# A change to a kernel

A Trainium2 kernel in raw Bass. Each change is traced through the code before it is run; then its result is given, and at the end why.

## The inputs

From the reference program:

~~~python
kernel_name = 'mk_xattn_ffn_d2_seqx_r8_b511b6'
~~~

The reference program's inputs, by name, type and shape:

~~~text
x: float32 [4, 256, 128]
ctx_1024: float32 [4, 512, 128]
mask_BxSxS2_bf1: bool [4, 256, 512]
mask_Bx1xSxS2_ik1: int32 [4, 1, 256, 512]
L0_xattn_Wq: float32 [128, 128]
L0_xattn_Wkv: float32 [128, 256]
L0_xattn_Wo: float32 [128, 128]
L0_ffn_W_r: float32 [128, 128]
L0_ffn_W_k: float32 [128, 128]
L0_ffn_W_v: float32 [128, 128]
L0_ffn_mu_r: float32 [128]
L0_ffn_mu_k: float32 [128]
L1_xattn_wQ_w: float32 [128, 128]
L1_xattn_wQ_b: float32 [128]
L1_xattn_wK_w: float32 [128, 128]
L1_xattn_wK_b: float32 [128]
L1_xattn_wV_w: float32 [128, 128]
L1_xattn_wV_b: float32 [128]
L1_xattn_wO_w: float32 [128, 128]
L1_xattn_wO_b: float32 [128]
L1_ffn_router_w: float32 [8, 128]
L1_ffn_gate_w: float32 [8, 352, 128]
L1_ffn_up_w: float32 [8, 352, 128]
L1_ffn_down_w: float32 [8, 128, 352]
~~~

## The kernel

This version passes the check below. Parts that the changes do not touch are left out, as marked.

~~~python
import concourse.bass as bass
from concourse import mybir
from contextlib import ExitStack
F32 = mybir.dt.float32
BF16 = mybir.dt.bfloat16
I32 = mybir.dt.int32
U32 = mybir.dt.uint32
ALU = mybir.AluOpType
ACT = mybir.ActivationFunctionType
AX_X = mybir.AxisListType.X
P = 128
B, SQ, SK, D = 4, 256, 512, 128
QT, KT = SQ // P, SK // P
TILES = B * QT
TOK = B * SQ
H0, D0 = 2, 64
H1, D1 = 16, 8
SPLIT = 3
ROWS = SPLIT * SPLIT * D1
GH = 4
GROUPS = H1 // GH
UNITS = B * GROUPS
MROWS = 2 * GH
R = MROWS + ROWS
TILE_ROWS = 64
MAX_AT = slice(TILE_ROWS, TILE_ROWS + MROWS)
LEADING = ((0, 0, 3), (24, 1, 3), (48, 2, 2), (TILE_ROWS + MROWS, 2, 1))
AGAIN = ((R, 0, 3), (R + 24, 1, 2), (R + 40, 2, 1))
PART_LOADS = len(LEADING + AGAIN)
E, I = 8, 352
ITILES = [(0, 128), (128, 128), (256, 96)]
HALF = P // 2
PHASE_BATCHES = (range(B // 2), range(B // 2, B))
PHASE_TOK = tuple(SQ * len(bs) for bs in PHASE_BATCHES)
PHASE_STEPS = tuple((E + (n - E) // HALF + 1) // 2 for n in PHASE_TOK)
PHASE_AT = (0, PHASE_STEPS[0])
STEPS = sum(PHASE_STEPS)
BIN_HALVES = tuple(n // HALF for n in PHASE_TOK)
BINS_ROWS = tuple(HALF * (E * n + 2 * k - n) for n, k in zip(BIN_HALVES, PHASE_STEPS))
EXPERT = 2 * I + 3 * D
STAGES = 7
STAGES_SOONER = 3
BIG = float(2 ** 32)
EPS = 1e-5
VW = D1 + 1
ROW = 2 * D + 1
NO_TOKEN = 1 << 20
YBUFS = 8
W_SIZES = [("Wq0", 128), ("Wk0", 128), ("Wv0", 128), ("Wo0", 256), ("Wr", 128), ("Wk", 128), ("Wv", 128),
           ("wQ", 128), ("wK", 128), ("wV", 128), ("wO", 128), ("router", E), ("mu_r", 1), ("mu_k", 1),
           ("bQ", 1), ("bK", 1), ("bV", 128), ("bO", 128)]
W_FIRST = 3 * 128
C_SIZES = [("ident", 128), ("tri", 128), ("rank8", 64), ("floor8", 64), ("thresholds", E * BIN_HALVES[0]), ("upto", 64), ("bins", QT * E),
           ("ids", TILES), ("row0", PHASE_STEPS[0]), ("slot_tile", 2 * PHASE_STEPS[0] * E)]
C_FIRST = 128
def columns(sizes):
    at, out = 0, {}
    for name, n in sizes:
        out[name] = (at, at + n)
        at += n
    return out, at
WCOL, WTOT = columns(W_SIZES)
CCOL, CTOT = columns(C_SIZES)
N0 = B * H0 * QT
SLOTS = N0 + 2
PLACE = {name: "A" for name in ("lnT", "q", "PV", "l2T", "rr", "vv", "l3T", "wO", "nT", "lg")}
PLACE |= {name: "M" for name in ("k0_", "wo", "kk", "fm", "oT", "pos", "Q")}
PLACE |= {name: "T" for name in ("v0_", "K", "V")}
MOVED = {}
AHEAD = 2
EARLY_AT = {"Q": 13, "parts": 13, "n0": -7, "q": -5, "k0_": -5, "PV": 5, "kk": 9, "wo": 6, "s2": 6, "n2": 7, "fm": 8, "n3": 12, "l2T": 8}
LATE_AT = {"k2": 9, "V": 4, "l3T": 12, "s0": -8, "rr": 9, "lnT": -6, "v0_": 2, "vv": 11, "s3": 11, "K": 3}
def beside0(offsets, extra):
    out = {u: list(extra.get(u, ())) for u in range(SLOTS)}
    for name, at in offsets.items():
        for b in range(AHEAD if at < 0 else 0, B):
            if 0 <= 4 * b + at < SLOTS:
                out[4 * b + at].append((name, b))
    return out
# ... lines 80 to 82 left out
FIRST_Q = {15: (0, 4), 16: (4, 8), 17: (8, 12)}
LEAD = 6
BINS_FILLED_AT = {(2, 0): 0, (8, 0): 1}
# ... lines 86 to 101 left out
ROWS_SOONER = PHASE_STEPS[0]
ROWS_IN_AT = {4: (8, 9), 5: (10,), 6: (11, 12), 7: (13,), 8: (14,), 9: (15,)}
def experts_parts():
    return [(s, part) for s in range(-2, STEPS + 1) for part in range(3)]
def phase_of(b):
    return b // len(PHASE_BATCHES[0])
def scores_at(u):
    return (u + 4, u + 5) if u % 2 == 0 and u + 4 < N0 else ()
def jobs_in_order():
    jobs = [("lnT0", "A"), ("k0_0", "M"), ("q0", "A")] + [(f"S{v}", f"S{v}") for v in range(4)]
    jobs += [("lnT1", "A"), ("k0_1", "M"), ("q1", "A")]
    for u in range(SLOTS):
        jobs += [(f"S{v}", f"S{v % 4}") for v in scores_at(u)]
        jobs += [(f"{n}{b}", PLACE[n]) for n, b in EARLY0[u] if n in PLACE]
        if u < N0:
            jobs.append((f"T{u}", f"T{u % 2}"))
        jobs += [(f"{n}{b}", PLACE[n].replace("T", f"T{(u + 1) % 2}")) for n, b in LATE0[u] if n in PLACE]
        jobs += [(f"QS{n}", f"S{n % 4}") for n in range(*FIRST_Q.get(u, (0, 0)))]
    jobs.append(("X0", "M"))
    for u in range(UNITS):
        for j in range(GH):
            if j == 0 and u >= 1:
                jobs.append((f"W{u - 1}", "A"))
            if j == 2 and u + 1 < UNITS:
                jobs.append((f"X{u + 1}", "M"))
            if j == 3 and u >= 1:
                jobs.append((f"O{u - 1}", "M"))
            jobs += [(f"{n}{b}", MOVED.get((n, b), PLACE[n])) for n, b in BESIDE1.get((u, j), []) if n in PLACE]
    jobs += [(f"W{UNITS - 1}", "A"), (f"O{UNITS - 1}", "M")]
    for at in experts_parts():
        jobs += [(f"{n}{b}", "M") for n, b in BESIDE2.get(at, []) if n in PLACE]
    return jobs
def placed(jobs):
    used, out = {}, {}
    for name, at in jobs:
        out[name] = (at, used.get(at, 0))
        used[at] = used.get(at, 0) + 1
    return out, used
JOBS, JOBS_AT = placed(jobs_in_order())
def norms_in_order():
    out = [("s0", 0), ("s0", 1)]
    for u in range(SLOTS):
        out += [n for n in EARLY0[u] + LATE0[u] if n[0] in ("s0", "s2", "s3")]
    for w in range(UNITS):
        for j in range(GH):
            out += [n for n in BESIDE1.get((w, j), []) if n[0] in ("s2", "s3", "s4")]
    return out + [n for at in experts_parts() for n in BESIDE2.get(at, []) if n[0] == "s4"]
NORM = {name: k + 1 for k, name in enumerate(norms_in_order())}
SCALED_BY_POOL = {("n3", 2), ("n2", 3), ("n3", 3), ("n4", 0), ("n4", 1), ("n4", 2)}
NORM_OF = {"n0": "s0", "n2": "s2", "n3": "s3", "n4": "s4"}
def build(nc, x_d, ctxT_d, m0_d, m1_d, m1k_d, w_d, moe_d, c_d, sel_d, out_d):
    scrK = nc.dram_tensor("k_parts_dram", (B, SPLIT, P, SK), BF16, kind="Internal").ap()
    scrQ = nc.dram_tensor("q_parts_dram", (B, SPLIT, P, SQ), BF16, kind="Internal").ap()
    bins_d = [nc.dram_tensor(f"binned{ph}_dram", (n, ROW), F32, kind="Internal").ap() for ph, n in enumerate(BINS_ROWS)]
    with ExitStack() as ctx:
        def sb(name, shape, dt=F32):
            return ctx.enter_context(nc.sbuf_tensor(name, shape, dt))[:]
        def sem(name):
            return ctx.enter_context(nc.semaphore(name))
        ps = ctx.enter_context(nc.psum_tensor("banks", [P, 8, 512], F32))[:]
        PLACES = {f"S{k}": ps[:, k, :] for k in range(4)} | {f"T{k}": ps[:, 4 + k, :] for k in range(2)}
        PLACES |= {"A": ps[:, 6, :], "M": ps[:, 7, :]}
        k_raw = sb("k_region", [P, 16384])
        q_raw = sb("q_region", [P, 8192])
        p_raw = sb("p_region", [P, 8192])
        c_raw = sb("ctx_region", [P, 2048])
        m0b = sb("mask0_bias", [P, TILES * SK], BF16)
        m1b = sb("mask1_bias", [P, TILES, SK], BF16)
        m1kb = sb("mask1_bias_by_key", [P, B * KT, SQ], BF16)
        v1 = sb("values1", [P, B * KT, H1, VW])
        junk = sb("scores_unused", [P, 2, SK], BF16)
        row = sb("token_rows", [P, TILES, ROW])
        lnT = sb("normed_T", [P, TOK])
# ... lines 175 to 180 left out
        mixed = sb("mixed_weights", [P, 4, P])
        ln2T = sb("normed2_T", [P, SQ + 1])
        kact = sb("key_act", [P, SQ])
        gate = sb("gate", [P, QT, D])
        fq = sb("some_key", [P, 2, SQ])
        ln3T = sb("normed3_T", [P, SQ])
        q_rest = sb("q_split_rest", [P, SQ])
        q_parts = sb("q_split_parts", [P, SPLIT, SQ], BF16)
        stats = sb("ln_stats", [P, TILES, 6])
        mv = sb("ln_mean_var", [P, TILES, 2])
# ... lines 191 to 200 left out
        def W(name):
            return w[:, WCOL[name][0]:WCOL[name][1]]
        def C(name):
            return cst[:, CCOL[name][0]:CCOL[name][1]]
        def x(t):
            return row[:, t, D:2 * D]
        def ln(t):
            return row[:, t, 0:D]
        ident = C("ident")
        kst = k_raw.bitcast(BF16)
        qst = q_raw.bitcast(BF16)
# ... lines 212 to 216 left out
        k_parts = q_raw[:, 6656:8192].bitcast(BF16).rearrange("p (r i n) -> p r i n", r=2, i=SPLIT)
        m1i = k_raw[:, 8192:12288].bitcast(I32).rearrange("p (t k) -> p t k", t=TILES)
        m1ki = k_raw[:, 12288:16384].bitcast(I32).rearrange("p (t k) -> p t k", t=B * KT)
        pr0 = p_raw[:, 0:4096].rearrange("p (r k) -> p r k", r=8)
        pt0 = p_raw[:, 4096:8192].rearrange("p (r h t q) -> p r h t q", r=2, h=H0, t=KT)
# ... lines 222 to 226 left out
        rt = m0b.bitcast(F32)[:, 1024:2048]
        moe_w = k_raw[:, 0:E * EXPERT]
        stage = k_raw[:, E * EXPERT:(E + STAGES) * EXPERT].rearrange("p (r n) -> p r n", r=STAGES)
        gin = q_raw[:, 0:STEPS * ROW].rearrange("p (s c) -> p s c", s=STEPS)
        ginT = q_raw[:, 4112:4368].rearrange("p (r q) -> p r q", r=2)
        hT = q_raw[:, 4368:5136].rearrange("p (r q) -> p r q", r=2)
        eg = q_raw[:, 5136:5840].rearrange("p (r q) -> p r q", r=2)
        hh = q_raw[:, 5840:6544].rearrange("p (r q) -> p r q", r=2)
        yo = q_raw[:, 6544:6544 + YBUFS * D].rearrange("p (r q) -> p r q", r=YBUFS)
        te = lambda c, b: rt[:, c + 16 * b:c + 16 * (b + 1)].rearrange("p (t e) -> p t e", e=E)
        hotB = rt[:, 320:352].bitcast(BF16)
# ... lines 238 to 242 left out
        ctx_in = [sem(f"ctx_in{b}") for b in range(B)]
        m0_in = [sem(f"m0_in{b}") for b in range(B)]
        m1_in, m1k_in = sem("m1_in"), sem("m1k_in")
        full = {k: sem(f"place_full_{k}") for k in PLACES}
        free = {k: sem(f"place_free_{k}") for k in PLACES}
        const_bf, tri_set, ones_set, mix_done, row0_set = sem("const_bf"), sem("tri_set"), sem("ones_set"), sem("mix_done"), sem("row0_set")
        ln0_done, ln2_done, ln3_done, ln4_done = sem("ln0_done"), sem("ln2_done"), sem("ln3_done"), sem("ln4_done")
        dve_step = sem("dve_step")
        half_set, var_ready, rstd_ready = sem("half_set"), sem("var_ready"), sem("rstd_ready")
        m0_conv, m1_conv, m1k_conv = sem("m0_conv"), sem("m1_conv"), sem("m1k_conv")
        exp0 = sem("exp0")
        k_part, k_split, k_wr = sem("k_part"), sem("k_split"), sem("k_wr")
        q_split, q_wr = sem("q_split"), sem("q_wr")
        k_in = [sem(f"k_in{b}") for b in range(B)]
        q_in = [sem(f"q_in{b}") for b in range(B)]
        kact_done = sem("kact_done")
        xb_done = sem("xb_done")
        vones = sem("values_ones")
        nm_hi, rd_done = sem("neg_max1_high"), sem("inv_sum1_done")
        sq_ready, sq_used = sem("score_q_ready"), sem("score_q_used")
        negmax1 = sem("negmax1")
        st_ready, exp1 = sem("score_k_ready"), sem("exp1")
        moe_w_in, blank_set, ids_set = sem("moe_w_in"), sem("blank_set"), sem("ids_set")
        bins_blank = [sem(f"bins_blank{ph}") for ph in range(2)]
        staged = [sem(f"staged{r}") for r in range(STAGES)]
# ... lines 268 to 276 left out
        def bank(job):
            return PLACES[JOBS[job][0]]
        def half(job):
            return bank(job)[:, 0:SQ]
        def claim(eng, job):
            k, before = JOBS[job]
            if before:
                eng.wait_ge(free[k], before)
        def arrived(eng, job):
            k, before = JOBS[job]
            eng.wait_ge(full[k], before + 1)
        def filled(ins, job):
            ins.then_inc(full[JOBS[job][0]], 1)
        def emptied(ins, job):
            ins.then_inc(free[JOBS[job][0]], 1)
        def copied(eng, job):
            k, before = JOBS[job]
            eng.wait_ge(free[k], before + 1)
        def pipeline(step, first=-2, end=STEPS + 1):
            for s in range(first, end):
                step(s, s % 2, lambda n: 0 <= n < STEPS)
        @block.sync
        def _(sp):
            def rows_of(b):
                return x_d.rearrange("(t p) c -> p t c", p=P)[:, QT * b:QT * (b + 1), :]
            def context(b):
                sp.dma_start(c_raw[:, b * SK:(b + 1) * SK], ctxT_d[:, b * SK:(b + 1) * SK]).then_inc(ctx_in[b], 16)
            sp.dma_start(row[:, 0:QT, D:2 * D], rows_of(0)).then_inc(x_in[0], 16)
            sp.dma_start(ident, c_d[:, 0:C_FIRST]).then_inc(ident_in, 16)
            sp.dma_start(w[:, 0:W_FIRST], w_d[:, 0:W_FIRST]).then_inc(w0_in, 16)
            context(0)
            for b in range(1, B):
                sp.dma_start(row[:, QT * b:QT * (b + 1), D:2 * D], rows_of(b)).then_inc(x_in[b], 16)
            context(1)
            sp.dma_start(w[:, W_FIRST:], w_d[:, W_FIRST:]).then_inc(w_in, 16)
            sp.dma_start(cst[:, C_FIRST:], c_d[:, C_FIRST:]).then_inc(c_in, 16)
            context(2)
            context(3)
            sp.dma_start(m1ki, m1k_d).then_inc(m1k_in, 16)
            sp.dma_start(m1i, m1_d).then_inc(m1_in, 16)
            def keys_out(b):
                sp.wait_ge(k_split, b + 1)
                sp.dma_start(scrK[b].rearrange("i p n -> p i n"), k_parts[:, b % 2, :, :]).then_inc(k_wr, 16)
            def keys_back(b):
                sp.wait_ge(k_wr, 16 * (b + 1))
                sp.dma_start(k_raw[MAX_AT, b * 4096:(b + 1) * 4096].rearrange("p (u n) -> p u n", u=GROUPS),
                             sel_d[0:MROWS, :].unsqueeze(1).broadcast_to([MROWS, GROUPS, GH * SK // 2])).then_inc(k_in[b], 16)
                for at, i, n in LEADING + AGAIN:
                    sp.dma_start(kst[at:at + n * D1, b * H1 * SK:(b + 1) * H1 * SK],
                                 scrK[b, i].rearrange("(d h) n -> d (h n)", h=H1).unsqueeze(0)
                                 .broadcast_to([n, D1, H1 * SK])).then_inc(k_in[b], 16)
            def queries_out(b):
                sp.dma_start(q_raw[MAX_AT, b * 2048:(b + 1) * 2048].rearrange("p (u n) -> p u n", u=2),
                             sel_d[MROWS:2 * MROWS, :].unsqueeze(1).broadcast_to([MROWS, 2, 1024])).then_inc(q_in[b], 16)
                sp.wait_ge(q_split, b + 1)
                sp.dma_start(scrQ[b].rearrange("j p n -> p j n"), q_parts).then_inc(q_wr, 16)
                sp.wait_ge(q_wr, 16 * (b + 1))
                for at, i, n in LEADING + AGAIN:
                    first = at == TILE_ROWS + MROWS and SPLIT - 1
                    sp.dma_start(qst[at:at + n * D1, b * H1 * SQ:(b + 1) * H1 * SQ],
                                 scrQ[b, first:first + n].rearrange("j (d h) n -> (j d) (h n)", h=H1)).then_inc(q_in[b], 16)
            keys_out(0)
            keys_back(0)
            keys_out(1)
            keys_back(1)
            keys_out(2)
            arrived(sp, f"S{N0 - 1}")
            sp.wait_ge(m0_conv, TILES - QT)
            queries_out(0)
            keys_out(3)
            sp.wait_ge(m1_conv, B)
            keys_back(2)
            arrived(sp, f"PV{B - 1}")
# ... lines 350 to 353 left out
            queries_out(3)
            sp.wait_ge(st_ready, 2 * GROUPS * GH)
            sp.dma_start(moe_w[:, 0:7 * EXPERT], moe_d[:, 0:7 * EXPERT]).then_inc(moe_w_in, 16)
            sp.wait_ge(st_ready, 3 * GROUPS * GH)
            sp.dma_start(moe_w[:, 7 * EXPERT:], moe_d[:, 7 * EXPERT:]).then_inc(moe_w_in, 16)
            second = {}
            def whose(ph, steps):
                lo = PHASE_STEPS[ph] + steps[0] - PHASE_AT[ph]
                _, r = nc.values_load_multi_w_load_instructions(experts[ph][:, lo:lo + len(steps)], engines=[sp.engine], min_val=0,
                                                                max_val=E - 1,
                                                                skip_runtime_bounds_check_because="the table is clamped to it")
                for k, s in enumerate(steps):
                    second[s] = r[k]
            def weights_in(s):
                if s >= STAGES:
                    sp.wait_ge(y_ready, s - STAGES + 1)
                sp.dma_start(stage[:, s % STAGES, :], moe_d[:, bass.ds(second[s] * EXPERT, EXPERT)]).then_inc(staged[s % STAGES], 16)
# ... lines 371 to 384 left out
            for r in range(YBUFS):
                sp.wait_ge(out_done[r], 16 * len(range(r, STEPS, YBUFS)))
        @block.gpsimd
        def _(pool):
            g = nc.gpsimd
            def inverse_root(what, b):
                pool.wait_ge(var_ready, NORM[what, b])
                ts = slice(QT * b, QT * (b + 1))
                g.tensor_tensor(rstd[:, ts], veps[:, ts], mhalf[:, ts], ALU.pow).then_inc(rstd_ready, 1)
                kind = {"s2": "n2", "s3": "n3", "s4": "n4"}.get(what)
                if (kind, b) in SCALED_BY_POOL:
                    pool.wait_ge(rstd_ready, NORM[what, b])
                    for t in range(QT * b, QT * (b + 1)):
                        last = g.tensor_scalar(ln(t), x(t), mv[:, t, 0:1], rstd[:, t:t + 1], ALU.subtract, ALU.mult)
                    last.then_inc({"n2": ln2_done, "n3": ln3_done, "n4": ln4_done}[kind], 1)
            def mask0(t):
                c = slice(t * SK, (t + 1) * SK)
                pool.wait_ge(m0_in[t // QT], 16)
                g.tensor_scalar(m0b[:, c], m0u[:, c], 1.0, -3.4e38, ALU.subtract, ALU.mult).then_inc(m0_conv, 1)
            def split_keys(b):
                f, p = k_rest, k_parts[:, b % 2]
                copied(pool, f"K{b}")
                if b >= 2:
                    pool.wait_ge(k_wr, 16 * (b - 1))
                g.tensor_copy(p[:, 0, :], f).then_inc(k_part, 1)
                pool.wait_ge(k_part, 3 * b + 1)
                g.tensor_tensor(f, f, p[:, 0, :], ALU.subtract).then_inc(k_part, 1)
                pool.wait_ge(k_part, 3 * b + 2)
                g.tensor_copy(p[:, 1, :], f).then_inc(k_part, 1)
                pool.wait_ge(k_part, 3 * b + 3)
                g.tensor_tensor(p[:, 2, :], f, p[:, 1, :], ALU.subtract).then_inc(k_split, 1)
            def output_bias(b):
                pool.wait_ge(w_in, 16)
                pool.wait_ge(ln3_done, b + 1)
                xs = row[:, QT * b:QT * (b + 1), D:2 * D]
                g.tensor_tensor(xs, xs, W("bO").unsqueeze(1).broadcast_to([P, QT, D]), ALU.add).then_inc(xb_done, 1)
            g.memset(mhalf, -0.5).then_inc(half_set, 1)
            g.memset(ln2T[:, 0:1], 0.0).then_inc(row0_set, 1)
            g.memset(onesB, 1.0).then_inc(ones_set, 1)
            pool.wait_ge(half_set, 1)
            inverse_root("s0", 0)
            g.memset(v1[:, :, :, D1], 1.0).then_inc(vones, 1)
            pool.wait_ge(ident_in, 16)
            g.tensor_copy(identB, ident).then_inc(const_bf, 1)
            inverse_root("s0", 1)
# ... lines 430 to 432 left out
            mask0(4)
            pool.wait_ge(c_in, 16)
            g.tensor_copy(triB, C("tri")).then_inc(tri_set, 1)
            g.tensor_copy(binsB, C("bins")).then_inc(tri_set, 1)
# ... lines 437 to 460 left out
            def scatter(b):
                pool.wait_ge(ln4_done, b + 1)
                pool.wait_ge(slot_done, b + 1)
                pool.wait_ge(bins_blank[phase_of(b)], 16)
                for t in range(QT * b, QT * (b + 1)):
                    g.indirect_dma_start(bins_d[phase_of(b)], bass.IndirectOffsetOnAxis(ap=slot_u[:, t:t + 1], axis=0),
                                         row[:, t, :], None).then_inc(scattered, 16)
            def rows_in(s):
                ph = 0 if s < PHASE_AT[1] else 1
                pool.wait_ge(rows_done, 2 * (ph + 1))
                pool.wait_ge(scattered, 16 * QT * (PHASE_BATCHES[ph][-1] + 1))
                g.indirect_dma_start(gin[:, s, :], None, bins_d[ph], bass.IndirectOffsetOnAxis(ap=row_at[:, s:s + 1], axis=0))\
                    .then_inc(gin_in[s], 16)
            pool.wait_ge(ids_set, 1)
            for b in PHASE_BATCHES[0]:
                inverse_root("s4", b)
# ... lines 477 to 483 left out
            def step(s, par, there):
# ... lines 485 to 491 left out
                if there(s - 1):
                    pool.wait_ge(gin_in[s - 1], 16)
                    pool.wait_ge(y_copied, s)
                    g.indirect_dma_start(out_d, bass.IndirectOffsetOnAxis(ap=gin[:, s - 1, 2 * D:ROW].bitcast(U32), axis=0),
                                         yo[:, (s - 1) % YBUFS, :], None, bounds_check=TOK - 1, oob_is_err=False)\
# ... lines 497 to 499 left out
        def _(act):
            a = nc.scalar
            def masks_in(b):
                act.dma_start(m0u[:, b * QT * SK:(b + 1) * QT * SK], m0_d[:, b * QT * SK:(b + 1) * QT * SK]).then_inc(m0_in[b], 16)
            def tokens(b):
                return slice(b * SQ, (b + 1) * SQ)
            def beside(kind, b):
                job = f"{kind}{b}"
                if kind == "lnT":
                    arrived(act, job)
                    emptied(a.activation(lnT[:, tokens(b)], half(job), ACT.Copy), job)
                if kind == "q":
                    arrived(act, job)
                    emptied(a.activation(q0T[:, tokens(b)], half(job), ACT.Copy, scale=-float(D0) ** -0.5), job)
                if kind == "k0_":
                    arrived(act, job)
                    emptied(a.activation(k0T[:, b * SK:(b + 1) * SK], bank(job), ACT.Copy), job)
                if kind == "v0_":
                    arrived(act, job)
                    emptied(a.activation(v0[:, b * KT:(b + 1) * KT, :], bank(job).rearrange("p (t c) -> p t c", t=KT), ACT.Copy), job)
                if kind == "K":
                    arrived(act, job)
                    if b >= 1:
                        act.wait_ge(k_split, b)
                    emptied(a.activation(k_rest, bank(job), ACT.Identity, bias=W("bK")), job)
                if kind == "l2T":
                    arrived(act, job)
                    act.wait_ge(row0_set, 1)
                    emptied(a.activation(ln2T[:, 1:SQ + 1], half(job), ACT.Copy), job)
                if kind == "PV":
                    arrived(act, job)
                    emptied(a.activation(lnT[:, tokens(b)], half(job), ACT.Copy), job)
                if kind == "kk":
                    arrived(act, job)
                    if b >= 1:
                        arrived(act, f"vv{b - 1}")
                    emptied(a.activation(kact, half(job), ACT.Relu), job)
                if kind == "rr":
                    arrived(act, job)
                    emptied(a.activation(gate, half(job).rearrange("p (t c) -> p t c", t=QT), ACT.Tanh, scale=0.5), job)
                if kind == "l3T":
                    arrived(act, job)
                    emptied(a.activation(ln3T, half(job), ACT.Copy), job)
                if kind == "oT":
                    arrived(act, job)
                    emptied(a.activation(lnT[:, tokens(b)], half(job), ACT.Copy), job)
                if kind == "nT":
                    arrived(act, job)
                    emptied(a.activation(n3T[:, tokens(b)], half(job), ACT.Copy), job)
            for b in range(B):
                masks_in(b)
            def weights0(u):
                copied(act, f"S{u}")
                a.activation(pr0[:, u % 8, :], pr0[:, u % 8, :], ACT.Exp, bias=mn0[:, u:u + 1], scale=-1.0,
                             accum_out=den0[:, u:u + 1]).then_inc(exp0, 1)
            def weights0_by_key(u):
                b, q, h = u // 4, u // 2 % 2, u % 2
                arrived(act, f"T{u}")
                if b >= 2:
                    arrived(act, f"PV{b - 2}")
                emptied(a.activation(pt0[:, b % 2, h, :, q * P:(q + 1) * P], bank(f"T{u}").rearrange("p (t q) -> p t q", t=KT),
                                     ACT.Copy), f"T{u}")
# ... lines 562 to 573 left out
            def minus_max_rows(u):
                arrived(act, f"X{u}")
                src = half(f"X{u}")[:, 0:P].bitcast(BF16)[MAX_AT, :]
                dst = qst[MAX_AT, u * GH * SQ:(u + 1) * GH * SQ].rearrange("p (j q) -> p j q", j=GH)
                emptied(a.activation(dst, src.unsqueeze(1).broadcast_to([MROWS, GH, SQ]), ACT.Copy), f"X{u}")
            def copy_out(u):
                arrived(act, f"W{u}")
                if u >= 2:
                    arrived(act, f"O{u - 2}")
                emptied(a.activation(osb[:, u % 2, :], half(f"W{u}"), ACT.Copy), f"W{u}")
            def exps(u, j):
                n = 4 * u + j
                act.wait_ge(st_ready, n + 1)
                if j == 0 and u >= 2:
                    arrived(act, f"W{u - 2}")
                c = 2 * (j % 2)
                a.activation(pt[:, u % 2, j, :, :].rearrange("p (c t) q -> p c (t q)", c=2), ps[:, c:c + 2, :],
                             ACT.Exp, scale=float(D1) ** -0.5).then_inc(exp1, 1)
            minus_max_rows(0)
            for u in range(UNITS):
                for j in range(GH):
                    if j == 2 and u >= 1:
                        copy_out(u - 1)
                    if (u, j) in BINS_FILLED_AT:
                        ph = BINS_FILLED_AT[u, j]
                        act.wait_ge(blank_set, 2)
                        act.dma_start(bins_d[ph].rearrange("(s p) c -> p s c", p=P),
                                      blank.unsqueeze(1).broadcast_to([P, BINS_ROWS[ph] // P, ROW])).then_inc(bins_blank[ph], 16)
                    exps(u, j)
                    if j == 2 and u + 1 < UNITS:
# ... lines 604 to 634 left out
        def _(dve):
            v = nc.vector
            steps = [0]
            def chain(ins):
                steps[0] += 1
                ins.then_inc(dve_step, 1)
                dve.wait_ge(dve_step, steps[0])
            def layer_stats(ts):
                for t in ts:
                    last = v.bn_stats(stats[:, t, :], x(t))
                chain(last)
                for t in ts:
                    last = v.bn_aggr(mv[:, t, :], stats[:, t, :])
                chain(last)
                return v.tensor_scalar(veps[:, ts[0]:ts[-1] + 1], mv[:, ts[0]:ts[-1] + 1, 1], EPS, None, ALU.add)
            def layer_scale(what, b, done):
                dve.wait_ge(rstd_ready, NORM[NORM_OF[what], b])
                for t in range(QT * b, QT * (b + 1)):
                    last = v.tensor_scalar(ln(t), x(t), mv[:, t, 0:1], rstd[:, t:t + 1], ALU.subtract, ALU.mult)
                last.then_inc(done, 1)
            def beside(kind, b):
# ... lines 656 to 700 left out
                if kind in ("s2", "s3", "s4"):
                    layer_stats(ts).then_inc(var_ready, 1)
                if kind == "n3" and (kind, b) not in SCALED_BY_POOL:
                    layer_scale("n3", b, ln3_done)
                if kind == "c1":
# ... lines 706 to 711 left out
                    v.tensor_scalar(m1kb[:, ks, :], m1ki[:, ks, :], 0.0, -BIG, ALU.is_equal, ALU.mult).then_inc(m1k_conv, 1)
                if kind == "fm":
                    arrived(dve, job)
                    emptied(v.tensor_scalar(fq[:, b % 2, :], half(job), -float(SK) * BIG, None, ALU.is_gt), job)
                    copied(dve, job)
                if kind == "Q":
                    arrived(dve, job)
                    ins = v.scalar_tensor_tensor(q_rest, half(job), W("bQ"), fq[:, b % 2, :], ALU.add, ALU.mult)
                    emptied(ins, job)
                    copied(dve, job)
                if kind == "parts":
                    if b >= 1:
                        dve.wait_ge(q_wr, 16 * b)
                    chain(v.tensor_copy(q_parts[:, 0, :], q_rest))
                    chain(v.tensor_tensor(q_rest, q_rest, q_parts[:, 0, :], ALU.subtract))
                    chain(v.tensor_copy(q_parts[:, 1, :], q_rest))
                    v.tensor_tensor(q_parts[:, 2, :], q_rest, q_parts[:, 1, :], ALU.subtract).then_inc(q_split, 1)
                if kind == "wO":
                    dve.wait_ge(xb_done, b + 1)
                    arrived(dve, job)
                    xs = row[:, QT * b:QT * (b + 1), D:2 * D]
                    ins = v.tensor_tensor(xs, xs, half(job).rearrange("p (t c) -> p t c", t=QT), ALU.add)
                    emptied(ins, job)
                    copied(dve, job)
                if kind == "n4" and (kind, b) not in SCALED_BY_POOL:
                    layer_scale("n4", b, ln4_done)
                if kind == "hot":
# ... lines 739 to 745 left out
            def per_tile(c, b):
                return rt[:, c + QT * b:c + QT * (b + 1)]
            def alongside(ins):
                steps[0] += 1
                ins.then_inc(dve_step, 1)
# ... lines 751 to 785 left out
            def table_ends(ph):
                n = BIN_HALVES[ph]
                upto = rt[:, 912:976].rearrange("p (e j) -> p e j", e=E)
                chain(v.reduce_sum(ntile, flags.rearrange("p (e j) -> p e j", e=E), AX_X))
                alongside(v.tensor_scalar(spare, ntile, -1.0, float(n), ALU.mult, ALU.add))
                chain(v.tensor_tensor(upto, ntile.unsqueeze(1).broadcast_to([P, E, E]), C("upto").rearrange("p (e j) -> p e j", e=E), ALU.mult))
                chain(v.reduce_sum(tend, upto, AX_X))
# ... lines 793 to 808 left out
            def masked_min(u):
                b, q = u // 4, u // 2 % 2
                t = QT * b + q
                arrived(dve, f"S{u}")
                if t >= QT:
                    dve.wait_ge(m0_conv, t - QT + 1)
                if u >= 8:
                    arrived(dve, f"T{u - 8}")
                ins = v.tensor_tensor_reduce(out=pr0[:, u % 8, :], in0=bank(f"S{u}"), in1=m0b[:, t * SK:(t + 1) * SK], scale=1.0,
                                             scalar=float("3e38"), op0=ALU.add, op1=ALU.min, accum_out=mn0[:, u:u + 1])
                emptied(ins, f"S{u}")
            def maximum(u, j, q, scores):
                return v.tensor_tensor_reduce(out=junk[:, q, :], in0=scores, in1=m1b[:, QT * (u // 4) + q, :],
                                              scale=1.0, scalar=-3e38, op0=ALU.add, op1=ALU.max,
                                              accum_out=mx1[:, u % 2, q, j:j + 1])
            def first_maximum(n):
                u, j, q = n // 8, n % 8 // 2, n % 2
                arrived(dve, f"QS{n}")
                dve.wait_ge(m1_conv, 1)
                if n >= 2:
                    copied(dve, f"QS{n - 2}")
                emptied(maximum(u, j, q, bank(f"QS{n}")), f"QS{n}")
                if n % 8 == 7:
                    for k in range(n - 3, n + 1):
                        copied(dve, f"QS{k}")
                    minus_maximum(u)
            def minus_maximum(u):
                par = u % 2
                if u >= 2:
                    arrived(dve, f"X{u - 2}")
                v.tensor_scalar(nm1[:, par, :, 0, :], mx1[:, par, :, :], -1.0, None, ALU.mult).then_inc(nm_hi, 1)
                dve.wait_ge(nm_hi, u + 1)
                v.scalar_tensor_tensor(nm1[:, par, :, 1, :], mx1[:, par, :, :], -1.0, nm1[:, par, :, 0, :],
                                       ALU.mult, ALU.subtract).then_inc(negmax1, 1)
# ... lines 843 to 860 left out
            def maxima(h):
                u, j = h // GH, h % GH
                if u % 4 == 0:
                    dve.wait_ge(m1_conv, u // 4 + 1)
                for q in range(QT):
                    dve.wait_ge(sq_ready, 2 * (h - LEAD) + q + 1)
                    maximum(u, j, q, ps[:, 4 + q, :]).then_inc(sq_used, 1)
            def normalise(u):
                par, b, grp = u % 2, u // 4, u % 4
                arrived(dve, f"O{u}")
                src = half(f"O{u}").rearrange("p (q j c) -> p q j c", q=QT, j=GH)
                v.reciprocal(rden[:, par, :, :], src[:, :, :, D1]).then_inc(rd_done, 1)
                dve.wait_ge(rd_done, u + 1)
                dst = otok[:, QT * b:QT * (b + 1), grp * 32:(grp + 1) * 32].rearrange("p q (j d) -> p q j d", j=GH)
                emptied(v.tensor_tensor(dst, src[:, :, :, 0:D1], rden[:, par, :, :].unsqueeze(3).broadcast_to([P, QT, GH, D1]),
                                        ALU.mult), f"O{u}")
# ... lines 877 to 916 left out
        def _(pe):
            m = nc.tensor
            def transposes(job, src, n):
                for t in range(n):
                    last = m.transpose(bank(job)[:, t * P:(t + 1) * P], src(t), ident)
                filled(last, job)
            def by_token(job, src, weight):
                for t in range(QT):
                    last = m.matmul(bank(job)[:, t * P:(t + 1) * P], src(t), W(weight), start=True, stop=True)
                filled(last, job)
            def at(b, t):
                return slice(b * SQ + t * P, b * SQ + (t + 1) * P)
            def context(b):
                pe.wait_ge(ctx_in[b], 16)
                return c_raw[:, b * SK:(b + 1) * SK]
            def values(job, b, weight):
                cx = context(b)
                for t in range(KT):
                    last = m.matmul(bank(job)[:, t * P:(t + 1) * P], cx[:, t * P:(t + 1) * P], W(weight), start=True, stop=True)
                filled(last, job)
            def beside(kind, b):
# ... lines 938 to 1015 left out
                if kind == "pos":
# ... lines 1017 to 1023 left out
                    for t in before:
                        n = min(QT, QT * (b + 1) - 1 - t)
                        last = m.matmul(out[:, (QT - n) * E:].rearrange("p (t e) -> p t e", e=E), onesB,
                                        hotB[:, t * E:(t + 1) * E].unsqueeze(1).broadcast_to([P, n, E]), start=False, stop=t == before[-1],
                                        skip_group_check=True)
                    if b == PHASE_BATCHES[ph][-1]:
# ... lines 1030 to 1034 left out
            def scores0(u):
                b, q, h = u // 4, u // 2 % 2, u % 2
                job = f"S{u}"
                claim(pe, job)
                copied(pe, f"q{b}")
                copied(pe, f"k0_{b}")
                r = slice(D0 * h, D0 * (h + 1))
                filled(m.matmul(bank(job), q0T[r, at(b, q)], k0T[r, b * SK:(b + 1) * SK], start=True, stop=True), job)
            def score_q(u, j, q, out):
                r = slice(TILE_ROWS * q, TILE_ROWS * (q + 1))
                return m.matmul(out, qst[r, (u * GH + j) * SQ + q * P:(u * GH + j) * SQ + (q + 1) * P],
                                kst[r, (u * GH + j) * SK:(u * GH + j + 1) * SK], start=True, stop=True)
            def batch_in(b):
                pe.wait_ge(k_in[b], 16 * (1 + PART_LOADS))
                pe.wait_ge(q_in[b], 16 * (1 + PART_LOADS))
            pe.wait_ge(ident_in, 16)
            pe.wait_ge(const_bf, 1)
            beside("lnT", 0)
            pe.wait_ge(w0_in, 16)
            beside("k0_", 0)
            beside("q", 0)
            for u in range(4):
                scores0(u)
            for kind in ("lnT", "k0_", "q"):
                beside(kind, 1)
            for u in range(SLOTS):
                for n in scores_at(u):
# ... lines 1062 to 1075 left out
            def scores_q(h):
                u, j = h // GH, h % GH
                if u % 4 == 0 and j == 0:
                    batch_in(u // 4)
                for q in range(QT):
                    if h > LEAD:
                        pe.wait_ge(sq_used, 2 * (h - LEAD))
                    else:
                        copied(pe, ("K", "V")[q] + str(B - 1))
                    score_q(u, j, q, ps[:, 4 + q, :]).then_inc(sq_ready, 1)
            def scores_k(u, j):
                b, n = u // 4, 4 * u + j
                if j == 0:
                    copied(pe, f"X{u}")
                if u % 4 == 0 and j == 0:
                    pe.wait_ge(m1k_conv, b + 1)
                if n >= 2:
                    pe.wait_ge(exp1, n - 1)
                else:
                    for c in range(2):
                        copied(pe, f"QS{2 * LEAD - 4 + 2 * n + c}")
                first = 2 * (j % 2)
                for c in range(2):
                    for half in range(2):
                        r = slice(64 * half, 64 * (half + 1))
                        o = slice(64 * (half ^ c), 64 * ((half ^ c) + 1))
                        m.matmul(ps[o, first + c, :], identB[r, r], m1kb[r, b * KT + 2 * c:b * KT + 2 * c + 2, :].rearrange("p t q -> p (t q)"),
                                 start=True, stop=False, skip_group_check=True)
                for c in range(2):
                    for t in range(2):
                        k = (u * GH + j) * SK + (2 * c + t) * P
                        last = m.matmul(ps[:, first + c, t * SQ:(t + 1) * SQ], kst[0:R, k:k + P],
                                        qst[0:R, (u * GH + j) * SQ:(u * GH + j + 1) * SQ], start=False, stop=True, skip_group_check=True)
                last.then_inc(st_ready, 1)
            def weigh(u, half_of_keys):
                b = u // 4
                if half_of_keys == 0:
                    claim(pe, f"W{u}")
                    pe.wait_ge(exp1, 4 * (u + 1))
                    if u % 4 == 0:
                        copied(pe, f"V{b}")
                for t in range(2 * half_of_keys, 2 * half_of_keys + 2):
                    for j in range(GH):
                        last = m.matmul(half(f"W{u}")[32 * j:32 * j + VW, :], v1[:, b * KT + t, u % 4 * GH + j, :], pt[:, u % 2, j, t, :],
                                        start=t == 0, stop=t == KT - 1)
                if half_of_keys == 1:
                    filled(last, f"W{u}")
            def turn_max(u):
                claim(pe, f"X{u}")
                pe.wait_ge(negmax1, u + 1)
                out = half(f"X{u}")[:, 0:P].bitcast(BF16)
                for q in range(QT):
                    last = m.transpose(out[MAX_AT, q * P:(q + 1) * P], nm1[:, u % 2, q, :, :].rearrange("p a j -> p (a j)"), identB)
                filled(last, f"X{u}")
            def turn_out(u):
                claim(pe, f"O{u}")
                copied(pe, f"W{u}")
                transposes(f"O{u}", lambda q: osb[:, u % 2, q * P:(q + 1) * P], QT)
            turn_max(0)
            for u in range(UNITS):
                for j in range(GH):
                    if GH * u + j + LEAD < GH * UNITS:
                        scores_q(GH * u + j + LEAD)
                    scores_k(u, j)
                    if j == 0 and u >= 1:
                        weigh(u - 1, 0)
                    if j == 1 and u >= 1:
                        weigh(u - 1, 1)
                    if j == 2 and u + 1 < UNITS:
                        turn_max(u + 1)
                    if j == 3 and u >= 1:
                        turn_out(u - 1)
                    for kind, b in BESIDE1.get((u, j), []):
                        beside(kind, b)
            pe.wait_ge(moe_w_in, 32)
            expert = []
            def load_expert(s):
                ph = s // PHASE_AT[1] if s < STEPS else 1
                ph = min(ph, 1)
                pe.wait_ge(experts_done, ph + 1)
                n = s - PHASE_AT[ph]
                _, r = nc.values_load_multi_w_load_instructions(experts[ph][:, n:n + 1], engines=[pe.engine], min_val=0, max_val=E - 1,
                                                                skip_runtime_bounds_check_because="the table is clamped to it")
                expert.append(r[0])
            def half_weights(s, r, c, n):
                if r == 0:
                    return moe_w[:, bass.ds(expert[s] * EXPERT + c, n)]
                return stage[:, s % STAGES, c:c + n]
            def step(s, par, there):
                nxt = par ^ 1
                if there(s + 1):
# ... lines 1167 to 1171 left out
                    for k in range(2):
                        first, second = (half_weights(s + 1, r, k * I, I) for r in range(2))
                        m.matmul(ps[0:HALF, 4 + k - 2 * nxt, 0:I], ginT[:, nxt, 0:HALF], first, start=True, stop=True)
                        last = m.matmul(ps[HALF:P, 4 + k - 2 * nxt, 0:I], ginT[:, nxt, HALF:P], second, start=True, stop=True)
                    last.then_inc(gu_ready, 1)
# ... lines 1177 to 1211 left out
def kernel(**inputs):
# ... lines 1213 to 1216 left out
    def by_dim(t):
        return t.reshape(t.shape[0], H1, D1).transpose(0, 2, 1).reshape(t.shape[0], D)
    def col(t):
        return t.reshape(D, 1)
# ... lines 1221 to 1236 left out
    def put(name, value):
        const[:, CCOL[name][0]:CCOL[name][1]] = np.asarray(value, np.float32).reshape(-1, CCOL[name][1] - CCOL[name][0])
# ... lines 1239 to 1241 left out
    put("rank8", np.tile(E - e, TILES))
    put("floor8", np.tile(0.5 * (e == E - 1), TILES))
    put("thresholds", np.tile(HALF * np.arange(BIN_HALVES[0]), E))
    put("upto", e[None, :] <= e[:, None])
    put("bins", np.tile(PHASE_TOK[0] // P * e, QT))
# ... lines 1247 to 1253 left out
    def rows(t):
        return np.ascontiguousarray(t.reshape(TILES, P, SK).transpose(1, 0, 2)).reshape(P, TILES * SK)
# ... lines 1256 to 1258 left out
    for n, (at, size) in enumerate(ITILES):
# ... lines 1260 to 1276 left out
    args = [nc.dram_tensor(k, t.shape, mybir.dt.from_np(t.dtype), kind="ExternalInput").ap() for k, t in arrays.items()]
    out = nc.dram_tensor("out_dram", (TOK, D), F32, kind="ExternalOutput").ap()
# ... lines 1279 to 1282 left out
~~~

## The check

Each version is built for the chip and then run in the instruction-level simulator with its race detector on. The run must end, and the outputs must be finite and agree with the reference within bounds. A version can fail by a data race, a semaphore race, a deadlock, NaN or inf, wrong values, a read of memory that it has not written, or a refusal by the build. The simulator fills memory that was never written with NaN and refuses most reads of bytes that still belong to an earlier tile.

## Change 1, to the kernel above

~~~diff
--- before.py
+++ after.py
@@ -24,9 +24,8 @@
 R = MROWS + ROWS
 TILE_ROWS = 64
 MAX_AT = slice(TILE_ROWS, TILE_ROWS + MROWS)
-LEADING = ((0, 0, 3), (24, 1, 3), (48, 2, 2), (TILE_ROWS + MROWS, 2, 1))
-AGAIN = ((R, 0, 3), (R + 24, 1, 2), (R + 40, 2, 1))
-PART_LOADS = len(LEADING + AGAIN)
+KEY_BLOCKS, SELECT_AT = 2 * SPLIT + 1, 2
+QUERY_BLOCKS, ZEROS_AT = 2 * P // (2 * D1), (8, 13)
 E, I = 8, 352
 ITILES = [(0, 128), (128, 128), (256, 96)]
 HALF = P // 2
@@ -120,7 +119,7 @@
     jobs.append(("X0", "M"))
     for u in range(UNITS):
         for j in range(GH):
-            if j == 0 and u >= 1:
+            if j == 1 and u >= 1:
                 jobs.append((f"W{u - 1}", "A"))
             if j == 2 and u + 1 < UNITS:
                 jobs.append((f"X{u + 1}", "M"))
@@ -150,8 +149,8 @@
 SCALED_BY_POOL = {("n3", 2), ("n2", 3), ("n3", 3), ("n4", 0), ("n4", 1), ("n4", 2)}
 NORM_OF = {"n0": "s0", "n2": "s2", "n3": "s3", "n4": "s4"}
 def build(nc, x_d, ctxT_d, m0_d, m1_d, m1k_d, w_d, moe_d, c_d, sel_d, out_d):
-    scrK = nc.dram_tensor("k_parts_dram", (B, SPLIT, P, SK), BF16, kind="Internal").ap()
-    scrQ = nc.dram_tensor("q_parts_dram", (B, SPLIT, P, SQ), BF16, kind="Internal").ap()
+    scrK = nc.dram_tensor("k_parts_dram", (B, KEY_BLOCKS, P, SK), BF16, kind="Internal").ap()
+    scrQ = nc.dram_tensor("q_parts_dram", (B, QUERY_BLOCKS, P, SQ), BF16, kind="Internal").ap()
     bins_d = [nc.dram_tensor(f"binned{ph}_dram", (n, ROW), F32, kind="Internal").ap() for ph, n in enumerate(BINS_ROWS)]
     with ExitStack() as ctx:
         def sb(name, shape, dt=F32):
@@ -252,6 +251,7 @@
         m0_conv, m1_conv, m1k_conv = sem("m0_conv"), sem("m1_conv"), sem("m1k_conv")
         exp0 = sem("exp0")
         k_part, k_split, k_wr = sem("k_part"), sem("k_split"), sem("k_wr")
+        fixed_wr = sem("fixed_wr")
         q_split, q_wr = sem("q_split"), sem("q_wr")
         k_in = [sem(f"k_in{b}") for b in range(B)]
         q_in = [sem(f"q_in{b}") for b in range(B)]
@@ -316,25 +316,34 @@
             sp.dma_start(m1i, m1_d).then_inc(m1_in, 16)
             def keys_out(b):
                 sp.wait_ge(k_split, b + 1)
-                sp.dma_start(scrK[b].rearrange("i p n -> p i n"), k_parts[:, b % 2, :, :]).then_inc(k_wr, 16)
+                for at, i, n in ((0, 0, 2), (SELECT_AT + 1, 2, 1), (SELECT_AT + 2, 0, SPLIT)):
+                    sp.dma_start(scrK[b, at:at + n].rearrange("i p n -> p i n"), k_parts[:, b % 2, i:i + n, :]).then_inc(k_wr, 16)
             def keys_back(b):
-                sp.wait_ge(k_wr, 16 * (b + 1))
-                sp.dma_start(k_raw[MAX_AT, b * 4096:(b + 1) * 4096].rearrange("p (u n) -> p u n", u=GROUPS),
-                             sel_d[0:MROWS, :].unsqueeze(1).broadcast_to([MROWS, GROUPS, GH * SK // 2])).then_inc(k_in[b], 16)
-                for at, i, n in LEADING + AGAIN:
-                    sp.dma_start(kst[at:at + n * D1, b * H1 * SK:(b + 1) * H1 * SK],
-                                 scrK[b, i].rearrange("(d h) n -> d (h n)", h=H1).unsqueeze(0)
-                                 .broadcast_to([n, D1, H1 * SK])).then_inc(k_in[b], 16)
+                sp.wait_ge(k_wr, 48 * (b + 1))
+                sp.wait_ge(fixed_wr, 16 * (b + 1))
+                for at, i, n in ((0, SELECT_AT + 2, SPLIT), (2 * SPLIT * D1, 0, SELECT_AT + 3)):
+                    sp.dma_start(kst[at:at + 2 * n * D1, b * H1 * SK:(b + 1) * H1 * SK],
+                                 scrK[b, i:i + n].rearrange("i (d h) n -> (i d) (h n)", h=H1).unsqueeze(0)
+                                 .broadcast_to([2, n * D1, H1 * SK])).then_inc(k_in[b], 16)
             def queries_out(b):
-                sp.dma_start(q_raw[MAX_AT, b * 2048:(b + 1) * 2048].rearrange("p (u n) -> p u n", u=2),
-                             sel_d[MROWS:2 * MROWS, :].unsqueeze(1).broadcast_to([MROWS, 2, 1024])).then_inc(q_in[b], 16)
+                every_other = [scrQ[b, at:at + 6].rearrange("(i t) p n -> t p i n", t=2) for at in (6, 10)]
                 sp.wait_ge(q_split, b + 1)
-                sp.dma_start(scrQ[b].rearrange("j p n -> p j n"), q_parts).then_inc(q_wr, 16)
-                sp.wait_ge(q_wr, 16 * (b + 1))
-                for at, i, n in LEADING + AGAIN:
-                    first = at == TILE_ROWS + MROWS and SPLIT - 1
-                    sp.dma_start(qst[at:at + n * D1, b * H1 * SQ:(b + 1) * H1 * SQ],
-                                 scrQ[b, first:first + n].rearrange("j (d h) n -> (j d) (h n)", h=H1)).then_inc(q_in[b], 16)
+                for j, blocks in ((0, scrQ[b, 0:3].rearrange("i p n -> p i n")), (0, every_other[1][0]),
+                                  (1, scrQ[b, 3:6].rearrange("i p n -> p i n")), (2, every_other[0][1])):
+                    sp.dma_start(blocks, q_parts[:, j, :].unsqueeze(1).broadcast_to([P, 3, SQ])).then_inc(q_wr, 16)
+                sp.dma_start(scrQ[b, 15], q_parts[:, 1, :]).then_inc(q_wr, 16)
+                sp.dma_start(scrQ[b, 6], q_parts[:, 2, :]).then_inc(q_wr, 16)
+                sp.wait_ge(q_wr, 96 * (b + 1))
+                sp.wait_ge(fixed_wr, 16 * (B + len(ZEROS_AT) * (b + 1)))
+                sp.dma_start(qst[:, b * H1 * SQ:(b + 1) * H1 * SQ],
+                             scrQ[b].rearrange("i (d h) n -> (i d) (h n)", h=H1)).then_inc(q_in[b], 16)
+            for b in range(B):
+                sp.dma_start(scrK[b, SELECT_AT].rearrange("(d u h) n -> d u (h n)", d=MROWS, u=GROUPS),
+                             sel_d.bitcast(BF16)[0:MROWS, :].unsqueeze(1).broadcast_to([MROWS, GROUPS, GH * SK])).then_inc(fixed_wr, 16)
+            for b in range(B):
+                for i in ZEROS_AT:
+                    sp.dma_start(scrQ[b, i].rearrange("(d u h) n -> d u (h n)", d=MROWS, u=2),
+                                 sel_d.bitcast(BF16)[MROWS:2 * MROWS, :].unsqueeze(1).broadcast_to([MROWS, 2, GH * SK])).then_inc(fixed_wr, 16)
             keys_out(0)
             keys_back(0)
             keys_out(1)
@@ -405,7 +414,7 @@
                 f, p = k_rest, k_parts[:, b % 2]
                 copied(pool, f"K{b}")
                 if b >= 2:
-                    pool.wait_ge(k_wr, 16 * (b - 1))
+                    pool.wait_ge(k_wr, 48 * (b - 1))
                 g.tensor_copy(p[:, 0, :], f).then_inc(k_part, 1)
                 pool.wait_ge(k_part, 3 * b + 1)
                 g.tensor_tensor(f, f, p[:, 0, :], ALU.subtract).then_inc(k_part, 1)
@@ -721,7 +730,7 @@
                     copied(dve, job)
                 if kind == "parts":
                     if b >= 1:
-                        dve.wait_ge(q_wr, 16 * b)
+                        dve.wait_ge(q_wr, 96 * b)
                     chain(v.tensor_copy(q_parts[:, 0, :], q_rest))
                     chain(v.tensor_tensor(q_rest, q_rest, q_parts[:, 0, :], ALU.subtract))
                     chain(v.tensor_copy(q_parts[:, 1, :], q_rest))
@@ -1045,8 +1054,8 @@
                 return m.matmul(out, qst[r, (u * GH + j) * SQ + q * P:(u * GH + j) * SQ + (q + 1) * P],
                                 kst[r, (u * GH + j) * SK:(u * GH + j + 1) * SK], start=True, stop=True)
             def batch_in(b):
-                pe.wait_ge(k_in[b], 16 * (1 + PART_LOADS))
-                pe.wait_ge(q_in[b], 16 * (1 + PART_LOADS))
+                pe.wait_ge(k_in[b], 32)
+                pe.wait_ge(q_in[b], 16)
             pe.wait_ge(ident_in, 16)
             pe.wait_ge(const_bf, 1)
             beside("lnT", 0)
@@ -1137,9 +1146,8 @@
                     if GH * u + j + LEAD < GH * UNITS:
                         scores_q(GH * u + j + LEAD)
                     scores_k(u, j)
-                    if j == 0 and u >= 1:
+                    if j == 1 and u >= 1:
                         weigh(u - 1, 0)
-                    if j == 1 and u >= 1:
                         weigh(u - 1, 1)
                     if j == 2 and u + 1 < UNITS:
                         turn_max(u + 1)
~~~

### Trace

1. Hunks in diff order.
 - Constants: `LEADING`, `AGAIN`, `PART_LOADS` go; `KEY_BLOCKS`=2·3+1=7, `SELECT_AT`=2, `QUERY_BLOCKS`=256/16=16, `ZEROS_AT`=(8,13) arrive.
 - Job order: `W{u-1}` in place A (bank 6) is listed at j=1, not j=0.
 - `scrK` grows to 7 blocks per batch, `scrQ` to 16.
 - New semaphore `fixed_wr`.
 - SP: `keys_out` makes 3 DMAs, `keys_back` 2, `queries_out` 6 writes and 1 read; 12 fixed DMAs from `sel_d` are added.
 - Pool's wait on `k_wr` becomes 48·(b-1); Vector's wait on `q_wr` becomes 96·b.
 - `batch_in` waits 32 and 16.
 - PE runs both halves of `weigh(u-1)` at j=1.

2. Key rows. `((0, 0, 2), (SELECT_AT + 1, 2, 1), (SELECT_AT + 2, 0, SPLIT))` writes blocks 0,1 = k0,k1; block 3 = k2; blocks 4,5,6 = k0,k1,k2. Block 2 is the selector. All 7 are written, none twice. `keys_back` first fills partitions 0-47 with blocks 4-6 twice, then 48-127 with blocks 0-4 twice. In 8-row blocks the key side is k0 k1 k2 k0 k1 k2 k0 k1 sel k2 k0 k0 k1 sel k2 k0. The selector stands at rows 64-71, which is `MAX_AT`, and again at 104-111.

3. Query rows. `every_other` with at=6 gives t=1 as blocks 7,9,11; with at=10 it gives t=0 as 10,12,14. So q0 goes to 0,1,2,10,12,14; q1 to 3,4,5,15; q2 to 7,9,11,6; the fixed rows to 8 and 13. All 16 are covered, with no overlap.

4. Are all nine products in rows 0-79 (`kst[0:R`, R=80)? Blocks 0-9 pair as k0q0 k1q0 k2q0 k0q1 k1q1 k2q1 k0q2 k1q2 sel·max k2q2. Each appears once, so `scores_k` is complete.

5. `score_q` for q=1 uses rows 64-127: sel·fixed, k2q2, k0q0, k0q2, k1q0, sel·fixed, k2q0, k0q1. The product k1q1, present before, is now missing. Is that a value fault? This score feeds only `maximum`, then `nm1`, and the result is added equally to every key through the selector row. The softmax divides by the sum formed from the same exponentials, through `v1`'s ones column and `rden`. A shift of the small k1q1 size cancels. The q=0 tile, rows 0-63, lacks k1q2 and k2q2, also small. Closed. The name `ZEROS_AT` says that the fixed query rows are zero; the host line that fills them is left out. The same rows of `sel_d` initialised `MAX_AT` before, where the q=1 tile also multiplied them by the selector.

6. Fixed shapes. `scrK[b,2]` is (128,512), viewed as d=8,u=4,h=4: [8,4,2048]. The earlier 1024 columns copied into the F32 `k_raw` become 2048 under `bitcast(BF16)`, so the source is [8,4,2048]. Row d·16+u·4+h is read back by `(d h)` with h=16 into partition d, columns (h n): the same picture as the old direct load of four copies. `scrQ[b,i]` is (128,256), d=8,u=2,h=8: [8,2,2048], equal again. The bitcast is on a DRAM argument and keeps rows contiguous. No dtype is converted, so SP may issue these DMAs.

7. Read-back shapes. n=3: the source is [2,24,8192] against destination [48,8192]; n=5: [2,40,8192] against [80,8192]. Element counts match. Block stride 65536 equals 8·8192, so `(i d)` merges. Destination partitions are consecutive in dim 0. The query read is 16 blocks of 8 rows = 128 partitions by 4096 columns, equal to H1·SQ. Descriptor counts are far below 65,535 per engine.

8. Counts. `k_wr`: 3·16=48 per batch, waits 48(b+1); Pool at b=2 waits 48 and at b=3 waits 96, which cover all reads of the older `k_parts` slot. `q_wr`: 4+1+1=6 DMAs, 96 per batch; Vector waits 96·b before rewriting `q_parts`. `k_in[b]`: 2 DMAs =32; `q_in[b]`: 16. All agree.

9. `fixed_wr` is shared by 12 DMAs issued before `keys_back(0)` waits only 16. Can other increments meet that wait? The Trainium skill's DMA page says that two DMAs in flight on one semaphore can satisfy an intermediate count before the first has landed, and that completion is not FIFO per issuing engine. As a wait on `fixed_wr` alone that is a real weakness for b=0..2 of the keys and of the queries. By b=0 there is slack: `keys_out(0)` must first wait for Pool's `k_split`, a long chain, but slack is not an order.

10. Would the check flag it? The original stream has `keys_out(2)`, then `keys_out(3)`, then `keys_back(2)` waiting `k_wr` at 48 out of a possible 64. No printed wait on `k_wr` itself makes the third DMA's completion precede the fourth's issue: `split_keys(3)` waits only 32, and `queries_out(0)` waits on `q_wr`. That version passes, so the detector seems to take increments from one issuing queue in order. All 12 `fixed_wr` DMAs come from SP alone. This is evidence about the checker, not a guarantee on the chip; the suspicion stays open at moderate weight.

11. New regions. The query load now writes `MAX_AT` rows after `q_wr`, where before they were written ahead of it. `minus_max_rows(u)` must follow. It needs X{u}, hence `negmax1`, hence scores that PE computes after `batch_in(u // 4)` waits `q_in`. For batch 0 the first maxima go through left-out PE lines around `FIRST_Q`. Closed for the printed path. Blocks 8 and 13 also need their fixed copies: the wait 16·(4+2(b+1)) is 96 for b=0 and 192 for b=3, the full 12 DMAs.

12. The moved `weigh`. At (u,1) PE issues `scores_k(u,1)`, which waits `exp1`≥4u; `weigh` then waits `exp1`≥4u, already met. Activation needs W{u-1} at `copy_out(u-1)` before `exps(u,2)`; PE fills it at j=1, before `scores_k(u,2)`. `exps(u,0)` waits W{u-2}, filled at (u-1,1). `turn_out(u-1)` at j=3 waits the copy of W{u-1}. No cycle, trying u=1, 8 and 15.

13. Does the index in place A stay right? PE order at j=1 is W, then `BESIDE1[(u,1)]`, which the job list follows. An A job at (u,0), u≥1, would formerly have waited for W{u-1}'s release while PE had not yet issued its second half; that would have deadlocked, so none stood there and indices in A keep their order. The body of `beside` is partly left out. The accumulation groups per 32-row quadrant are unchanged, each opened by `start=t == 0`.

14. Space: no SBUF or PSUM changes; DRAM scratch grows and one semaphore is added.

15. Forecast. The layout, counts, shapes and the moved `weigh` all close. The riskiest new access is the read of `scrK[b, SELECT_AT]` behind `sp.wait_ge(fixed_wr, 16 * (b + 1))`. It closes only if increments from one queue count as ordered, as the existing `k_wr` use suggests. A pass is expected, with a semaphore race as the main alternative.

Verdict before the run: it passes the check (chance of passing: 73 in 100).

### Result

The version failed with a semaphore race.

~~~text
SemaphoreRace: SP (I-84) waits for semaphore $154 fixed_wr >= 16, which can be met by SP (I-66) (incremented it to 16) and also by SP (I-77) (incremented it to 192): on hardware the wait may pass after either.
~~~

## Trying a fix

Steps 9 and 10 found this fault: `fixed_wr` is shared by 12 SP DMAs. `fixed_wr >= 16` in `keys_back(0)` can be met by I-66 or by I-77, counted to 192. Repair: wait for all 192; `k_wr` in `keys_back(2)`, 144 of 192, gets its total likewise.

~~~diff
--- before.py
+++ after.py
@@ -320,6 +320,6 @@
                     sp.dma_start(scrK[b, at:at + n].rearrange("i p n -> p i n"), k_parts[:, b % 2, i:i + n, :]).then_inc(k_wr, 16)
             def keys_back(b):
-                sp.wait_ge(k_wr, 48 * (b + 1))
-                sp.wait_ge(fixed_wr, 16 * (b + 1))
+                sp.wait_ge(k_wr, 48 * (b + 1 if b < 2 else B))
+                sp.wait_ge(fixed_wr, 16 * B * (1 + len(ZEROS_AT)))
                 for at, i, n in ((0, SELECT_AT + 2, SPLIT), (2 * SPLIT * D1, 0, SELECT_AT + 3)):
                     sp.dma_start(kst[at:at + 2 * n * D1, b * H1 * SK:(b + 1) * H1 * SK],
@@ -335,5 +335,5 @@
                 sp.dma_start(scrQ[b, 6], q_parts[:, 2, :]).then_inc(q_wr, 16)
                 sp.wait_ge(q_wr, 96 * (b + 1))
-                sp.wait_ge(fixed_wr, 16 * (B + len(ZEROS_AT) * (b + 1)))
+                sp.wait_ge(fixed_wr, 16 * B * (1 + len(ZEROS_AT)))
                 sp.dma_start(qst[:, b * H1 * SQ:(b + 1) * H1 * SQ],
                              scrQ[b].rearrange("i (d h) n -> (i d) (h n)", h=H1)).then_inc(q_in[b], 16)
~~~

Every wait on `fixed_wr` now asks for 16·4·3 = 192, the sum of all 12 DMAs, so no subset can meet it. All are issued before `keys_out(0)`, and `keys_out(3)` precedes `keys_back(2)`, so neither total can deadlock. The remaining risk is a fault hidden behind the first, in the new scratch layout, the left-out SP lines or the moved `weigh`; the printed shapes and counts close, so a pass is likelier. Chance of passing: 80 in 100.

The patched version passed the check.

The run confirms that full-total waits on `fixed_wr` cure the reported race; the patched version was not run on a chip. The `k_wr` hunk was not tested alone, and the kernel before the change passed with a partial count there. It gives up an overlap: `keys_back(2)` now waits for `keys_out(3)`. `keys_back(0)` likewise now waits for the fixed rows of `scrQ`, which it does not read.

## Why change 1 failed

The deciding rule: of DMA increments in flight on one semaphore, one that a wait does not count is safe only when ordered after the wait or after the increments counted. The twelve fixed DMAs have neither order. The Trainium skill's DMA page agrees: completion is not FIFO per issuing engine.

Before the change the selector load signalled `k_in[b]`, awaited only at its full total.

On a chip too the count of `fixed_wr` alone does not show that the selector rows have landed, and the wait for `k_split` gives time, not order.

The trace in hindsight. Step 9 found the exact wait and the right skill rule. Step 10 then discounted it: "the detector seems to take increments from one issuing queue in order". That was assumed from `k_wr`, whose passing was not explained. The message refutes the inference, since both increments named come from SP. Step 15 rested the pass on it. Twelve increments issued with no wait between them and a first wait of 16 were printed, and should have decided the forecast.

Step 5 errs in one item: rows 0-63 are blocks 0-7, and block 7 is k1q2, so the q=0 tile lacks only k2q2. Its conclusion that a shift cancels is unaffected. Step 9's remark about the queries is a true second place, partial at 96, 128 and 160 for b=0 to 2; the patched version no longer has it. Step 9 is too narrow about the keys: `16 * (b + 1)` is 64 at b=3, still below 192 because the eight `scrQ` DMAs share the semaphore, so that wait was partial for every b.

To carry over. When several DMAs are issued without a wait between them on one semaphore, compare each wait with the count that the semaphore reaches once all of them have landed. A wait below that count proves nothing about a particular DMA, even if all were issued from one queue, unless something else orders the increments that the wait leaves out after the wait or after those that it counts.
